# Graph attention layer with layernorm, ReLU input and residual add

A Trainium2 kernel in raw Bass, and a series of changes to it. Each change is traced through the code, then its result is given.

The kernel normalises `x`, projects it to `h` with two extra score columns, and writes the masked softmax weight as `max(R, p)` times a per-source factor `u` folded into `h`. It loops over 4 chunks of 1024 destination nodes, and in each over 16 pairs of source tiles that rotate through 4 slots of `adj_s`, `w_hi` and `w_lo`. The scalar engine takes signs and high parts, the vector engine masks and takes low parts, and the tensor engine accumulates into 8 PSUM banks. Chunks 0 to 2 are evacuated to `y` and finished under the next chunk; the last chunk is finished straight from `ps`, with its residual loaded as `x_end` into slot 0 of `adj_s`. Counting semaphores order every engine and DMA.

## The reference

~~~python
import numpy as np
import jax
import jax.numpy as jnp
def _softmax(x, axis=-1):
    return jax.nn.softmax(x, axis=axis)
def _gelu(x):
    return jax.nn.gelu(x, approximate=True)
def _silu(x):
    return jax.nn.silu(x)
def _sigmoid(x):
    return jax.nn.sigmoid(x)
def _layernorm(x, axis=-1, eps=1e-05):
    m = jnp.mean(x, axis=axis, keepdims=True)
    v = jnp.var(x, axis=axis, keepdims=True)
    return (x - m) / jnp.sqrt(v + eps)
def _scatter_add(tgt, idx, src, axis=0):
    return tgt.at[idx].add(src)
def _segment_sum(src, seg, n):
    return jax.ops.segment_sum(src, seg, n)
kernel_name = 'mk_adj_preln_d1_adj_r2_2b2e38'
def setup_inputs(seed: int=0):
    np.random.seed(seed)
    _w = jnp.asarray
    def _rec_inputs():
        import jax
        import jax.numpy as jnp
        _gk = jax.random.key(seed)
        x = -0.0002928 + 1 * jax.random.normal(jax.random.fold_in(_gk, 1), (4096, 256), jnp.float32)
        _a = jax.random.bernoulli(jax.random.fold_in(_gk, 2), 0.00390625, (4096, 4096))
        adj = _a.astype(jnp.int32)
        return (x, adj)
    x, adj = _rec_inputs()
    def _L0_gnn_setup():
        import jax, jax.numpy as jnp
        import numpy as np
        N = 4096
        IN_F = 256
        OUT_F = 256
        ALPHA = 0.2
        key = jax.random.key(seed)
        k1, k2, k3, k4, k5 = jax.random.split(key, 5)
        inp = jax.random.normal(k1, (N, IN_F), dtype=jnp.float32)
        adj = jax.random.randint(k2, (N, N), 0, 2, dtype=jnp.int32)
        W1 = jax.random.normal(k3, (IN_F, OUT_F), dtype=jnp.float32) * (1.0 / np.sqrt(IN_F))
        b1 = jnp.zeros((OUT_F,), dtype=jnp.float32)
        a = jax.random.normal(k4, (2 * OUT_F,), dtype=jnp.float32) * (1.0 / np.sqrt(2 * OUT_F))
        a1 = a[:OUT_F]
        a2 = a[OUT_F:]
        b2 = jnp.zeros((), dtype=jnp.float32)
        return {'inp': inp, 'adj': adj, 'W1': W1, 'b1': b1, 'a1': a1, 'a2': a2, 'b2': b2}
    _L0_gnn_all = _L0_gnn_setup()
    _L0_gnn_in = {k: v for k, v in _L0_gnn_all.items() if k in ('W1', 'b1', 'a1', 'a2', 'b2')}
    del _L0_gnn_all
    return {'x': x, 'adj': adj, 'L0_gnn_W1': _L0_gnn_in['W1'], 'L0_gnn_b1': _L0_gnn_in['b1'], 'L0_gnn_a1': _L0_gnn_in['a1'], 'L0_gnn_a2': _L0_gnn_in['a2'], 'L0_gnn_b2': _L0_gnn_in['b2']}
def reference(x, adj, L0_gnn_W1, L0_gnn_b1, L0_gnn_a1, L0_gnn_a2, L0_gnn_b2):
    import jax
    import jax.numpy as jnp
    def _L0_gnn_ref(inp, adj, W1, b1, a1, a2, b2):
        import jax, jax.numpy as jnp
        import numpy as np
        N = 4096
        IN_F = 256
        OUT_F = 256
        ALPHA = 0.2
        h = inp @ W1 + b1
        e = jax.nn.leaky_relu((h @ a1)[:, None] + (h @ a2)[None, :] + b2, ALPHA)
        attention = jnp.where(adj > 0, e, jnp.float32(-1000000000000.0))
        attention = jax.nn.softmax(attention, axis=1)
        h_prime = attention @ h
        return jax.nn.elu(h_prime)
    h = jnp.maximum(_layernorm(x, axis=-1), 0.0)
    x = x + _L0_gnn_ref(h, adj, L0_gnn_W1, L0_gnn_b1, L0_gnn_a1, L0_gnn_a2, L0_gnn_b2)
    return x
_drawn_inputs = setup_inputs
def setup_inputs(seed=0):
    import zlib
    import numpy as np
    out = dict(_drawn_inputs(seed))
    spreads = {'L0_gnn_b1': (0.0, 0.1)}
    factors = {}
    for name, (base, spread) in spreads.items():
        noise = np.random.default_rng([zlib.crc32(name.encode()), seed]).standard_normal(out[name].shape)
        drawn = base * np.exp(spread * noise) if base else spread * noise
        out[name] = jnp.asarray(drawn.astype(out[name].dtype))
    for name, factor in factors.items():
        out[name] = (out[name] * factor).astype(out[name].dtype)
    return out
~~~

## The kernel

This version passes the check below.

~~~python
from contextlib import ExitStack
import concourse.bass as bass
from concourse import mybir
P = 128
N = 4096
F = 256
KC = F // P
TILES = N // P
BANKS = 8
CW = BANKS * P
CHUNKS = N // CW
PAIRS = TILES // 2
SLOTS = 4
ROUNDS = PAIRS // SLOTS
GT = 4
GROUPS = TILES // GT
HALF_T = TILES // 2
HW = F + 2
EPS = 1e-5
SLOPE = 0.2
TOP = 70.0
HALF = 4
TINY = 2.0 ** -100
EARLY = 6 * GT
FIRST_ROUND, LAST_ROUND = 0, ROUNDS - 1
def pair_no(ic, r, c):
    return ic * PAIRS + r * SLOTS + c
def source(r, c):
    return r * (2 * SLOTS) + 2 * c
def ahead(ic, r, c, k):
    if c + k < SLOTS:
        return ic, r, c + k
    if r is LAST_ROUND:
        return ic + 1, 0, c + k - SLOTS
    return ic, r + 1, c + k - SLOTS
def at_least(n, least):
    return not isinstance(n, int) or n >= least
def build(nc, adj_t, x, W1, vectors, out):
    fp32, fp32r, i32 = mybir.dt.float32, mybir.dt.float32r, mybir.dt.int32
    ALU, ACT, AX = mybir.AluOpType, mybir.ActivationFunctionType, mybir.AxisListType
    ds = bass.ds
    x_v = x.rearrange("(t p) f -> p t f", p=P)
    out_v = out.rearrange("(t p) f -> p t f", p=P)
    ctx = ExitStack()
    with ctx:
        def sb(name, shape, dt=fp32):
            return ctx.enter_context(nc.sbuf_tensor(name, shape, dt))
        def over(name, shape, dt, host, skip=0):
            return nc.alloc_sbuf_tensor_at(name, shape, dt, offset=nc.lookup_mloc(host).addr + skip)
        def sem(name):
            return ctx.enter_context(nc.semaphore(name))
        hp_hi = sb("hp_hi", [P, TILES, HW], fp32r)
        hp_lo = sb("hp_lo", [P, TILES, HW], fp32r)
        h_raw = over("h_raw", [P, TILES, HW], fp32, hp_lo)
        R = sb("R", [P, N])
        adj_s = sb("adj_s", [P, SLOTS, 2, CW], i32)
        adj_w = adj_s[:, :, :, :].bitcast(fp32)
        w_hi = sb("w_hi", [P, SLOTS, 2, CW], fp32r)
        w_lo = sb("w_lo", [P, SLOTS, 2, CW], fp32r)
        y = sb("y", [P, BANKS, HW])
        e_s = sb("e_s", [P, HALF, F])
        o_s = sb("o_s", [P, BANKS, F])
        x_s = over("x_s", [P, TILES, F], fp32, w_lo)
        xn = over("xn", [P, 2, GT, F], fp32, w_hi, 2 * 2 * CW * 4)
        hnT = over("hnT", [P, 2, KC, GT * P], fp32r, w_hi, 3 * 2 * CW * 4)
        hnT_lo = over("hnT_lo", [P, 2, KC, GT * P], fp32r, w_hi, 2 * CW * 4)
        junk = over("junk", [P, 6, F], fp32, y)
        hsrep = over("hsrep", [P, KC, P], fp32, o_s)
        vec = over("vec", [P, 3 * F + 1], fp32, o_s, KC * P * 4)
        W_lo = over("W_lo", [P, KC, HW], fp32r, o_s, KC * P * 4 + (3 * F + 8) * 4)
        W1x = over("W1x", [P, KC, HW], fp32, y, 6 * F * 4)
        x_end = adj_w[:, 0, :, :].rearrange("p s (b f) -> p (s b) f", f=F)
        e_end = y
        W_hi = sb("W_hi", [P, KC, HW], fp32r)
        b1x = sb("b1x", [P, HW])
        w1a1 = sb("w1a1", [P, KC])
        ident = sb("ident", [P, P])
        ones = sb("ones", [P, P])
        stats = sb("stats", [P, GROUPS, GT, 6])
        mom = sb("mom", [P, GROUPS, 4, GT])
        mean = sb("mean", [P, TILES])
        var = sb("var", [P, TILES])
        std = sb("std", [P, TILES])
        rstd = sb("rstd", [P, TILES])
        shift = sb("shift", [P, TILES])
        eps = sb("eps", [P, 1])
        ba = sb("ba", [P, 2])
        hs = sb("hs", [P, KC, GROUPS])
        hsum = sb("hsum", [P, KC])
        h_sum = sb("h_sum", [P, HW])
        h_tiny = sb("h_tiny", [P, HW], fp32r)
        ones64 = sb("ones64", [P, P], fp32r)
        gm = sb("gm", [P, 8])
        p = sb("p", [P, TILES])
        u = sb("u", [P, TILES])
        s2 = sb("s2", [P, TILES])
        cr = sb("cr", [P, TILES])
        r_row = [sb(f"r_row{k}", [HALF_T, P]) for k in range(2)]
        r_rows = nc.dram_tensor("r_rows", (TILES, P), fp32, kind="Internal").ap()
        cp = sb("cp", [P, TILES])
        rden = sb("rden", [P, BANKS])
        ps = ctx.enter_context(nc.psum_tensor("ps", [P, BANKS, 512], fp32))
        H0 = 2
        T0 = (0, 6)
        RB = (1, 6)
        x_in = [sem(f"x_in{g}") for g in range(GROUPS)]
        w_in = sem("w_in")
        vec_in = sem("vec_in")
        adj_in = [sem(f"adj_in{s}") for s in range(SLOTS)]
        pool_c = sem("pool_c")
        pool_l = sem("pool_l")
        stat_ready = sem("stat_ready")
        rstd_ready = sem("rstd_ready")
        w1x_ready = sem("w1x_ready")
        g3_ready = sem("g3_ready")
        dve_c = sem("dve_c")
        const_ready = sem("const_ready")
        var_ready = sem("var_ready")
        std_ready = sem("std_ready")
        xn_act = sem("xn_act")
        tp_ready = sem("tp_ready")
        hn_ready = sem("hn_ready")
        hn_lo_ready = sem("hn_lo_ready")
        h_ready = sem("h_ready")
        h_kept = sem("h_kept")
        hsrep_ready = sem("hsrep_ready")
        hsum_ps = sem("hsum_ps")
        pmax_ready = sem("pmax_ready")
        pmaxT_ready = sem("pmaxT_ready")
        g1_ready = sem("g1_ready")
        g_ps = sem("g_ps")
        g_ready = sem("g_ready")
        c_ready = sem("c_ready")
        p_ready = sem("p_ready")
        u_ready = sem("u_ready")
        rT_ready = sem("rT_ready")
        r_ready = sem("r_ready")
        r_out = sem("r_out")
        R_in = sem("R_in")
        ones_col = sem("ones_col")
        tiny_ready = sem("tiny_ready")
        prep_done = sem("prep_done")
        eps_ready = sem("eps_ready")
        hp_tile = sem("hp_tile")
        dve_y = sem("dve_y")
        dve_o = sem("dve_o")
        hp_first = sem("hp_first")
        hp_whole = sem("hp_whole")
        hp_pair = sem("hp_pair")
        hp_ready = sem("hp_ready")
        signed = sem("signed")
        masked = sem("masked")
        hi_ready = sem("hi_ready")
        lo_ready = sem("lo_ready")
        pe_done = sem("pe_done")
        bank_done = sem("bank_done")
        evacuated = sem("evacuated")
        y_ready = sem("y_ready")
        e_ready = sem("e_ready")
        xo_in = sem("xo_in")
        x_end_in = sem("x_end_in")
        summed = sem("summed")
        rd_end = sem("rd_end")
        e_end_ready = sem("e_end_ready")
        em_end = sem("em_end")
        elu_end = sem("elu_end")
        o_end = sem("o_end")
        stored = sem("stored")
        stored_end = sem("stored_end")
        block = ctx.enter_context(nc.Block())
        @block.sync
        def _(sp):
            def load_nodes(g):
                sp.dma_start(x_s[:, g * GT:(g + 1) * GT, :], x_v[:, g * GT:(g + 1) * GT, :]).then_inc(x_in[g], 16)
            def load_adj(n, s):
                sp.dma_start(adj_s[:, s, :, :], adj_t[ds(n, 1), :, :, :].rearrange("a p s c -> p (a s) c"))\
                    .then_inc(adj_in[s], 16)
            def load_x(ic):
                sp.dma_start(o_s[:, :, :], x_v[:, ds(ic * BANKS, BANKS), :]).then_inc(xo_in, 16)
            def store(ic, hf):
                sp.wait_ge(summed, ic * 2 + hf + 2)
                sp.dma_start(out_v[:, ds(ic * BANKS + hf * HALF, HALF), :], o_s[:, hf * HALF:(hf + 1) * HALF, :])\
                    .then_inc(stored, 16)
            for g in range(GROUPS):
                load_nodes(g)
                if g == 3:
                    load_adj(0, 0)
            for s in range(1, SLOTS):
                load_adj(s, s)
            def spread(k):
                tiles = slice(k * HALF_T, (k + 1) * HALF_T)
                sp.wait_ge(r_ready, k + 1)
                sp.dma_start(r_rows[tiles, :], r_row[k][:, :]).then_inc(r_out, 16)
                sp.wait_ge(r_out, (k + 1) * 16)
                sp.dma_start(R[:, k * HALF_T * P:(k + 1) * HALF_T * P],
                             r_rows[tiles, :].rearrange("t p -> (t p)").partition_broadcast(P)).then_inc(R_in, 16)
            spread(0)
            spread(1)
            def chunk(ic, first=False, last=False):
                for r in range(ROUNDS):
                    for s in range(SLOTS):
                        n = pair_no(ic, r, s)
                        if not (last and r == LAST_ROUND):
                            sp.wait_ge(lo_ready, n + 1)
                            load_adj(n + SLOTS, s)
                        if not first and r in (2, 3) and s == 0:
                            store(ic - 1, r - 2)
                        if not last and (r, s) == (3, 3):
                            if not first:
                                sp.wait_ge(stored, ic * 32)
                            load_x(ic)
                        if last and (r, s) == (3, 0):
                            sp.wait_ge(lo_ready, n + 1)
                            sp.dma_start(x_end, x_v[:, (CHUNKS - 1) * BANKS:CHUNKS * BANKS, :]).then_inc(x_end_in, 16)
            chunk(0, first=True)
            with sp.Fori(1, CHUNKS - 1) as ic:
                chunk(ic)
            chunk(CHUNKS - 1, last=True)
            for ib in range(BANKS):
                sp.wait_ge(o_end, ib + 1)
                sp.dma_start(out_v[:, (CHUNKS - 1) * BANKS + ib, :], x_end[:, ib, :]).then_inc(stored_end, 16)
            sp.wait_ge(stored, (CHUNKS - 1) * 32)
            sp.wait_ge(stored_end, BANKS * 16)
        @block.gpsimd
        def _(pool):
            pool.memset(ones[:, :], 1.0).then_inc(pool_c, 1)
            pool.memset(ident[:, :], 0.0).then_inc(pool_c, 1)
            pool.wait_ge(pool_c, 2)
            pool.affine_select(out=ident[:, :], in_=ident[:, :], compare_op=ALU.not_equal, fill=1.0, base=0,
                               pattern=[[-1, P]], channel_multiplier=1).then_inc(pool_c, 1)
            links = [0]
            def link(ins):
                links[0] += 1
                ins.then_inc(pool_l, 1)
                pool.wait_ge(pool_l, links[0])
            def moments(g):
                pool.wait_ge(stat_ready, g + 1)
                st, mo = stats[:, g, :, :], mom[:, g, :, :]
                pool.tensor_tensor(mo[:, 0, :], st[:, :, 1], st[:, :, 4], ALU.add)
                pool.tensor_tensor(mo[:, 1, :], st[:, :, 1], st[:, :, 4], ALU.subtract)
                link(pool.tensor_tensor(mo[:, 2, :], st[:, :, 2], st[:, :, 5], ALU.add))
                pool.tensor_scalar(mean[:, g * GT:(g + 1) * GT], mo[:, 0, :], 0.5, None, ALU.mult)
                pool.tensor_tensor(mo[:, 3, :], mo[:, 1, :], mo[:, 1, :], ALU.mult)
                link(pool.tensor_scalar(mo[:, 2, :], mo[:, 2, :], 4.0 / F, None, ALU.mult))
                pool.tensor_tensor(var[:, g * GT:(g + 1) * GT], mo[:, 3, :], mo[:, 2, :], ALU.add).then_inc(var_ready, 1)
            def exponents(g):
                tiles = slice(g * GT, (g + 1) * GT)
                pool.wait_ge(h_kept, 2 * (g + 1))
                pool.tensor_scalar(cr[:, tiles], h_raw[:, tiles, F + 1], gm[:, 3:4], TOP, ALU.add, ALU.min)
                pool.tensor_copy(s2[:, tiles], h_raw[:, tiles, F])
                pool.tensor_scalar(cp[:, tiles], h_raw[:, tiles, F], -(1 - SLOPE), TOP, ALU.mult, ALU.min).then_inc(c_ready, 1)
            for g in range(4):
                moments(g)
            pool.wait_ge(g3_ready, 1)
            for g in range(GROUPS):
                if g + 4 < GROUPS:
                    moments(g + 4)
                exponents(g)
            pool.wait_ge(x_end_in, 16)
            for ib in range(BANKS):
                o = x_end[:, ib, :]
                pool.wait_ge(elu_end, ib + 1)
                pool.tensor_tensor(o, e_end[:, ib, 0:F], o, ALU.add).then_inc(o_end, 1)
        @block.scalar
        def _(act):
            act.dma_start(W1x[:, :, 0:F], W1.rearrange("(c p) f -> p c f", p=P)).then_inc(w_in, 16)
            act.dma_start(vec[:, :], vectors.partition_broadcast(P)).then_inc(vec_in, 16)
            def root(g):
                act.wait_ge(var_ready, g + 1)
                act.activation(std[:, g * GT:(g + 1) * GT], var[:, g * GT:(g + 1) * GT], ACT.Sqrt,
                               scale=0.25, bias=eps[:, 0:1]).then_inc(std_ready, 1)
            def normalise(g):
                act.wait_ge(rstd_ready, g + 1)
                if g >= 2:
                    act.wait_ge(tp_ready, KC * (g - 1))
                for t in range(GT):
                    tile = g * GT + t
                    last = act.activation(xn[:, g % 2, t, :], x_s[:, tile, :], ACT.Identity,
                                          scale=rstd[:, tile:tile + 1], bias=shift[:, tile:tile + 1])
                last.then_inc(xn_act, 1)
            def relu_T(g):
                if g >= 2:
                    act.wait_ge(h_ready, 2 * (g - 1))
                for kc in range(KC):
                    act.wait_ge(tp_ready, KC * g + kc + 1)
                    act.activation(hnT[:, g % 2, kc, :], ps[:, T0[g % 2] + kc, :], ACT.Relu,
                                   accum_out=hs[:, kc, g:g + 1]).then_inc(hn_ready, 1)
            def exp_r(k):
                act.wait_ge(rT_ready, k + 1)
                act.activation(r_row[k][:, :], ps[0:HALF_T, RB[k], 0:P], ACT.Exp).then_inc(r_ready, 1)
            def sign(ic, r, c):
                act.wait_ge(adj_in[c], (ic * ROUNDS + r + 1) * 16)
                act.activation(adj_w[:, c, :, :], adj_s[:, c, :, :], ACT.Sign).then_inc(signed, 1)
            def high(ic, r, c):
                n = pair_no(ic, r, c)
                act.wait_ge(masked, n + 1)
                if at_least(n, SLOTS):
                    act.wait_ge(pe_done, n - SLOTS + 1)
                act.activation(w_hi[:, c, :, :], adj_w[:, c, :, :], ACT.Relu).then_inc(hi_ready, 1)
            act.preload_act_table(ACT.Sqrt)
            act.wait_ge(eps_ready, 1)
            root(0)
            normalise(0)
            root(1)
            normalise(1)
            relu_T(0)
            sign(0, 0, 0)
            for g in range(GROUPS):
                if g == 5:
                    exp_r(0)
                if g + 1 < GROUPS:
                    relu_T(g + 1)
                if g == 0:
                    root(2)
                if g + 2 < GROUPS:
                    normalise(g + 2)
                if g + 3 < GROUPS:
                    root(g + 3)
                if g == 6:
                    act.wait_ge(c_ready, EARLY // GT)
                    act.activation(p[:, 0:EARLY], cp[:, 0:EARLY], ACT.Exp).then_inc(p_ready, 1)
                if g == 7:
                    high(0, 0, 0)
                if g == 2:
                    sign(0, 0, 1)
            exp_r(1)
            act.wait_ge(c_ready, GROUPS)
            act.activation(p[:, EARLY:TILES], cp[:, EARLY:TILES], ACT.Exp).then_inc(p_ready, 1)
            act.wait_ge(g_ready, 1)
            act.activation(u[:, :], s2[:, :], ACT.Exp, bias=gm[:, 4:5]).then_inc(u_ready, 1)
            def hp_begin():
                for jb in range(2):
                    act.activation(hp_hi[:, jb, :], h_raw[:, jb, :], ACT.Copy, scale=u[:, jb:jb + 1]).then_inc(hp_tile, 1)
            def scale_h(r, c):
                for s in range(2):
                    rows = h_raw[:, ds(source(r, c) + s, 1), :]
                    last = act.activation(rows, rows, ACT.Copy, scale=u[:, ds(source(r, c) + s, 1)])
                last.then_inc(hp_whole, 1)
            def round_h(r, c):
                pair = ds(source(r, c), 2)
                act.wait_ge(hp_whole, pair_no(0, r, c))
                act.activation(hp_hi[:, pair, :], h_raw[:, pair, :], ACT.Copy).then_inc(hp_pair, 1)
            def evacuate(ic):
                act.wait_ge(summed, 2 * ic + 1)
                for ib in range(BANKS):
                    if ib < BANKS - 1:
                        act.wait_ge(bank_done, ic * (BANKS - 1) + ib + 1)
                    else:
                        act.wait_ge(pe_done, ic * PAIRS + PAIRS)
                    act.activation(y[:, ib, :], ps[:, ib, 0:HW], ACT.Copy).then_inc(evacuated, 1)
            def exp_y(ic, hf, js):
                for j in js:
                    ib = hf * HALF + j
                    act.activation(e_s[:, j, :].unsqueeze(1), y[:, ds(ib, 1), 0:F], ACT.Exp,
                                   scale=rden[:, ds(ib, 1)]).then_inc(e_ready, 1)
            def round_of(ic, r, first, last):
                inner = r is not FIRST_ROUND and r is not LAST_ROUND
                for c in range(SLOTS):
                    if first and not (r is LAST_ROUND and c == SLOTS - 1):
                        round_h(*ahead(ic, r, c, 1)[1:])
                    if first and not (r is LAST_ROUND and c >= SLOTS - 2):
                        scale_h(*ahead(ic, r, c, 2)[1:])
                    if inner and c == 1 and not first:
                        act.wait_ge(y_ready, ic)
                        act.wait_ge(summed, (ic - 1) * 2 + r)
                    if not (first and r is FIRST_ROUND and c == 0):
                        high(ic, r, c)
                    if r is FIRST_ROUND and c == 0 and not first:
                        evacuate(ic - 1)
                    if not (last and r is LAST_ROUND and c >= SLOTS - 2):
                        sign(*ahead(ic, r, c, 2))
                    if inner and not first and c in (1, 2):
                        exp_y(ic - 1, r - 1, (2 * c - 2, 2 * c - 1))
            def chunk(ic, first=False, last=False):
                round_of(ic, FIRST_ROUND, first, last)
                with act.Fori(1, ROUNDS - 1) as r:
                    round_of(ic, r, first, last)
                round_of(ic, LAST_ROUND, first, last)
            act.wait_ge(ones_col, 1)
            act.wait_ge(u_ready, 1)
            hp_begin()
            scale_h(0, 1)
            chunk(0, first=True)
            with act.Fori(1, CHUNKS - 1) as ic:
                chunk(ic)
            chunk(CHUNKS - 1, last=True)
            for ib in range(BANKS):
                act.wait_ge(rd_end, ib + 1)
                act.activation(e_end[:, ib, 0:F], ps[:, ib, 0:F], ACT.Exp, scale=rden[:, ib:ib + 1]).then_inc(e_end_ready, 1)
        @block.tensor
        def _(pe):
            def transposes(g, u):
                pe.wait_ge(xn_act, g + 1)
                for kc in range(KC):
                    if at_least(g, 2):
                        pe.wait_ge(hn_lo_ready, (g - 2) * KC + kc + 1)
                    for t in range(GT):
                        last = pe.transpose(ps[:, T0[u] + kc, t * P:(t + 1) * P], xn[:, u, t, kc * P:(kc + 1) * P],
                                            ident[:, :])
                    last.then_inc(tp_ready, 1)
            def project(g, u):
                pe.wait_ge(hn_lo_ready, g * KC + KC)
                for t in range(GT):
                    if at_least(g, 1) and t % (GT // 2) == 0:
                        pe.wait_ge(h_kept, 2 * g - 1 + t // (GT // 2))
                    acc, node = ps[:, H0 + t, 0:HW], slice(t * P, (t + 1) * P)
                    for kc in range(KC):
                        pe.matmul(acc, hnT[:, u, kc, node], W_hi[:, kc, :], start=kc == 0, stop=False)
                        pe.matmul(acc, hnT[:, u, kc, node], W_lo[:, kc, :], start=False, stop=False)
                        last = pe.matmul(acc, hnT_lo[:, u, kc, node], W_hi[:, kc, :], start=False, stop=kc == KC - 1)
                    if t % (GT // 2) == GT // 2 - 1:
                        last.then_inc(h_ready, 1)
            pe.wait_ge(pool_c, 3)
            transposes(0, 0)
            pe.wait_ge(const_ready, 1)
            transposes(1, 1)
            project(0, 0)
            transposes(2, 0)
            project(1, 1)
            transposes(3, 1)
            project(2, 0)
            def turn_r(k):
                pe.wait_ge(c_ready, (k + 1) * HALF_T // GT)
                pe.transpose(ps[0:HALF_T, RB[k], 0:P], cr[:, k * HALF_T:(k + 1) * HALF_T], ident[:, :]).then_inc(rT_ready, 1)
            for k in range(2, GROUPS // 2):
                transposes(2 * k, 0)
                project(2 * k - 1, 1)
                transposes(2 * k + 1, 1)
                project(2 * k, 0)
                if k == 2:
                    turn_r(0)
                    pe.wait_ge(r_ready, 1)
            project(GROUPS - 1, 1)
            pe.wait_ge(hsrep_ready, 1)
            for kc in range(KC):
                last = pe.matmul(ps[:, 0, 0:F], hsrep[:, kc, :], W1x[:, kc, 0:F], start=kc == 0, stop=kc == KC - 1)
            last.then_inc(hsum_ps, 1)
            pe.wait_ge(pmax_ready, 1)
            pe.transpose(ps[0:1, 1, 0:P], gm[:, 0:1], ident[:, :]).then_inc(pmaxT_ready, 1)
            turn_r(1)
            pe.wait_ge(g1_ready, 1)
            pe.matmul(ps[:, H0, 0:1], ones[0:1, 0:P], gm[0:1, 1:2], start=True, stop=True).then_inc(g_ps, 1)
            def start_sum(ib):
                pe.matmul(ps[:, ib, 0:HW], ones64[:, :], h_tiny[:, :], start=True, stop=False)
            def pair(ic, m, b, first, begin=False):
                n = ic * PAIRS + m
                for part, w in ((0, w_hi), (1, w_lo)):
                    pe.wait_ge((hi_ready, lo_ready)[part], n + 1)
                    for s in range(2):
                        if first and part == 0:
                            if begin:
                                pe.wait_ge(hp_first, s + 1)
                            else:
                                pe.wait_ge(hp_ready, m)
                        hh = hp_hi[:, ds(2 * m + s, 1), :]
                        hl = hp_lo[:, ds(2 * m + s, 1), :]
                        for ib in range(BANKS):
                            acc = ps[:, ib, 0:HW].unsqueeze(1)
                            block_w = w[:, b, s, ib * P:(ib + 1) * P]
                            if begin and part == 0 and s == 0 and not first:
                                pe.wait_ge(evacuated, (ic - 1) * BANKS + ib + 1)
                                start_sum(ib)
                            last = pe.matmul(acc, block_w, hh, start=False, stop=False)
                            if part == 0:
                                pe.matmul(acc, block_w, hl, start=False, stop=False)
                last.then_inc(pe_done, 1)
            def last_pair(ic, m, b, first):
                pe.wait_ge(lo_ready, ic * PAIRS + m + 1)
                if first:
                    pe.wait_ge(hp_ready, m)
                for ib in range(BANKS):
                    acc = ps[:, ib, 0:HW].unsqueeze(1)
                    col = slice(ib * P, (ib + 1) * P)
                    for s in range(2):
                        hh = hp_hi[:, ds(2 * m + s, 1), :]
                        hl = hp_lo[:, ds(2 * m + s, 1), :]
                        pe.matmul(acc, w_hi[:, b, s, col], hh, start=False, stop=False)
                        pe.matmul(acc, w_hi[:, b, s, col], hl, start=False, stop=False)
                        last = pe.matmul(acc, w_lo[:, b, s, col], hh, start=False, stop=s == 1)
                    if ib < BANKS - 1:
                        last.then_inc(bank_done, 1)
                last.then_inc(pe_done, 1)
            def chunk(ic, first=False):
                for b in range(SLOTS):
                    pair(ic, b, b, first, begin=b == 0)
                with pe.Fori(1, ROUNDS - 1) as r:
                    for b in range(SLOTS):
                        pair(ic, r * SLOTS + b, b, first)
                for b in range(SLOTS - 1):
                    pair(ic, PAIRS - SLOTS + b, b, first)
                last_pair(ic, PAIRS - 1, SLOTS - 1, first)
            pe.wait_ge(prep_done, 1)
            pe.wait_ge(r_ready, 2)
            for ib in range(BANKS):
                start_sum(ib)
            chunk(0, first=True)
            with pe.Fori(1, CHUNKS) as ic:
                chunk(ic)
        @block.vector
        def _(dve):
            links = [0]
            def link(ins):
                links[0] += 1
                ins.then_inc(dve_c, 1)
                dve.wait_ge(dve_c, links[0])
            dve.sem_inc(summed, 1)
            dve.memset(eps[:, :], EPS).then_inc(eps_ready, 1)
            def statistics(g):
                dve.wait_ge(x_in[g], 16)
                for t in range(GT):
                    last = dve.bn_stats(stats[:, g, t, :], x_s[:, g * GT + t, :])
                last.then_inc(stat_ready, 1)
            def invert(g):
                tiles = slice(g * GT, (g + 1) * GT)
                dve.wait_ge(std_ready, g + 1)
                link(dve.reciprocal(rstd[:, tiles], std[:, tiles]))
                dve.scalar_tensor_tensor(shift[:, tiles], mean[:, tiles], -1.0, rstd[:, tiles], ALU.mult, ALU.mult)\
                    .then_inc(rstd_ready, 1)
            def low_T(g):
                if g >= 2:
                    dve.wait_ge(h_ready, 2 * (g - 1))
                for kc in range(KC):
                    dve.wait_ge(hn_ready, KC * g + kc + 1)
                    dve.scalar_tensor_tensor(hnT_lo[:, g % 2, kc, :], ps[:, T0[g % 2] + kc, :], 0.0,
                                             hnT[:, g % 2, kc, :].bitcast(fp32), ALU.max, ALU.subtract)\
                        .then_inc(hn_lo_ready, 1)
            def keep_h(g):
                for hf in range(2):
                    dve.wait_ge(h_ready, 2 * g + hf + 1)
                    t0 = hf * GT // 2
                    dve.tensor_tensor(h_raw[:, g * GT + t0:g * GT + t0 + GT // 2, :], ps[:, H0 + t0:H0 + t0 + GT // 2, 0:HW],
                                      b1x[:, :].unsqueeze(1).broadcast_to([P, GT // 2, HW]), ALU.add).then_inc(h_kept, 1)
            def weights():
                dve.wait_ge(w_in, 16)
                dve.wait_ge(vec_in, 16)
                dve.tensor_copy(b1x[:, 0:F], vec[:, 2 * F:3 * F])
                dve.memset(b1x[:, F:HW], 0.0)
                for kc in range(KC):
                    for a, dst in ((0, w1a1[:, kc:kc + 1]), (1, W1x[:, kc, F:F + 1])):
                        last = dve.tensor_tensor_reduce(out=junk[:, 2 * kc + a, :], in0=W1x[:, kc, 0:F], in1=vec[:, a * F:(a + 1) * F],
                                                        scale=1.0, scalar=0.0, op0=ALU.mult, op1=ALU.add, accum_out=dst)
                link(last)
                for kc in range(KC):
                    last = dve.tensor_scalar(W1x[:, kc, F + 1:HW], w1a1[:, kc:kc + 1], 1 - SLOPE, None, ALU.mult)
                last.then_inc(w1x_ready, 1)
            def split_weights():
                dve.wait_ge(w1x_ready, 1)
                link(dve.tensor_copy(W_hi[:, :, :], W1x[:, :, :]))
                dve.tensor_tensor(W_lo[:, :, :], W1x[:, :, :], W_hi[:, :, :].bitcast(fp32), ALU.subtract).then_inc(const_ready, 1)
            def scalars():
                for a in range(2):
                    last = dve.tensor_tensor_reduce(out=junk[:, 4 + a, :], in0=vec[:, 2 * F:3 * F], in1=vec[:, a * F:(a + 1) * F], scale=1.0,
                                                    scalar=0.0, op0=ALU.mult, op1=ALU.add, accum_out=ba[:, a:a + 1])
                link(last)
                link(dve.tensor_tensor(gm[:, 6:7], ba[:, 0:1], ba[:, 1:2], ALU.add))
                dve.tensor_scalar(gm[:, 3:4], gm[:, 6:7], vec[:, 3 * F:3 * F + 1], 1 - SLOPE, ALU.add, ALU.mult).then_inc(g3_ready, 1)
            def mask(ic, r, c):
                n = pair_no(ic, r, c)
                dve.wait_ge(signed, n + 1)
                for s in range(2):
                    sgn = adj_w[:, c, s, :]
                    last = dve.scalar_tensor_tensor(sgn, R[:, ds(ic * CW, CW)], p[:, ds(source(r, c) + s, 1)], sgn,
                                                    ALU.max, ALU.mult)
                last.then_inc(masked, 1)
            def low(ic, r, c):
                n = pair_no(ic, r, c)
                dve.wait_ge(hi_ready, n + 1)
                if at_least(n, SLOTS):
                    dve.wait_ge(pe_done, n - SLOTS + 1)
                dve.scalar_tensor_tensor(w_lo[:, c, :, :], adj_w[:, c, :, :], 0.0, w_hi[:, c, :, :].bitcast(fp32),
                                         ALU.max, ALU.subtract).then_inc(lo_ready, 1)
            statistics(0)
            statistics(1)
            invert(0)
            weights()
            invert(1)
            split_weights()
            low_T(0)
            statistics(2)
            scalars()
            statistics(3)
            for g in range(GROUPS):
                if 0 < g < GROUPS - 2:
                    invert(g + 2)
                if g + 1 < GROUPS:
                    low_T(g + 1)
                if g == 0:
                    invert(2)
                if g + 4 < GROUPS:
                    statistics(g + 4)
                if g == 4:
                    dve.wait_ge(pool_c, 3)
                    dve.memset(h_sum[:, F:F + 1], float(N))
                    link(dve.memset(h_sum[:, F + 1:HW], 0.0))
                    dve.tensor_scalar(ones64[:, :], ones[:, :], 1.0 / 64, None, ALU.mult)
                if g == 7:
                    dve.wait_ge(hn_ready, GROUPS * KC)
                    link(dve.reduce_sum(hsum[:, :], hs[:, :, :], AX.X))
                    for kc in range(KC):
                        last = dve.tensor_scalar(hsrep[:, kc, :], ones[:, :], hsum[:, kc:kc + 1], None, ALU.mult)
                    last.then_inc(hsrep_ready, 1)
                    dve.wait_ge(p_ready, 1)
                    dve.wait_ge(R_in, 16)
                    mask(0, 0, 0)
                keep_h(g)
            dve.wait_ge(h_kept, 2 * GROUPS)
            dve.reduce_max(gm[:, 0:1], h_raw[:, :, F], AX.X).then_inc(pmax_ready, 1)
            dve.wait_ge(pmaxT_ready, 1)
            dve.reduce_max(gm[0:1, 1:2], ps[0:1, 1, 0:P], AX.X).then_inc(g1_ready, 1)
            dve.wait_ge(c_ready, GROUPS)
            dve.wait_ge(pmax_ready, 1)
            dve.memset(h_raw[:, :, F], 1.0)
            dve.memset(h_raw[:, :, F + 1], 0.0).then_inc(ones_col, 1)
            dve.wait_ge(hsum_ps, 1)
            link(dve.scalar_tensor_tensor(h_sum[:, 0:F], b1x[:, 0:F], float(N), ps[:, 0, 0:F], ALU.mult, ALU.add))
            dve.wait_ge(g_ps, 1)
            dve.tensor_scalar(gm[:, 4:5], ps[:, H0, 0:1], -1.0, None, ALU.mult).then_inc(g_ready, 1)
            dve.tensor_scalar(h_tiny[:, :], h_sum[:, :], TINY, None, ALU.mult).then_inc(tiny_ready, 1)
            rest = slice(P // 2, P)
            dve.wait_ge(tiny_ready, 1)
            dve.scalar_tensor_tensor(h_tiny[rest, :], h_sum[rest, :], TINY, h_tiny[rest, :].bitcast(fp32),
                                     ALU.mult, ALU.subtract).then_inc(prep_done, 1)
            def invert_y(ic):
                dve.wait_ge(evacuated, ic * BANKS + BANKS)
                dve.reciprocal(rden[:, :], y[:, :, F]).then_inc(y_ready, 1)
            def output(ic, hf):
                k = ic * 2 + hf
                dve.wait_ge(e_ready, (k + 1) * HALF)
                dve.tensor_scalar(e_s[:, :, :], e_s[:, :, :], 1.0, -1.0, ALU.min, ALU.add).then_inc(dve_y, 1)
                dve.wait_ge(dve_y, k + 1)
                for j in range(HALF):
                    ib = hf * HALF + j
                    last = dve.scalar_tensor_tensor(e_s[:, j, :].unsqueeze(1), y[:, ds(ib, 1), 0:F], rden[:, ds(ib, 1)],
                                                    e_s[:, j, :].unsqueeze(1), ALU.mult, ALU.max)
                last.then_inc(dve_o, 1)
                dve.wait_ge(xo_in, ic * 16 + 16)
                dve.wait_ge(dve_o, k + 1)
                o = o_s[:, ds(hf * HALF, HALF), :]
                dve.tensor_tensor(o, e_s[:, :, :], o, ALU.add).then_inc(summed, 1)
            def low_h(r, c):
                pair = ds(source(r, c), 2)
                dve.wait_ge(hp_pair, pair_no(0, r, c))
                dve.tensor_tensor(hp_lo[:, pair, :], h_raw[:, pair, :], hp_hi[:, pair, :].bitcast(fp32), ALU.subtract)\
                    .then_inc(hp_ready, 1)
            def round_of(ic, r, first, last):
                inner = r is not FIRST_ROUND and r is not LAST_ROUND
                for c in range(SLOTS):
                    end = last and r is LAST_ROUND
                    if not (end and c == SLOTS - 1):
                        mask(*ahead(ic, r, c, 1))
                    low(ic, r, c)
                    if first and not (r is LAST_ROUND and c == SLOTS - 1):
                        low_h(*ahead(ic, r, c, 1)[1:])
                    if r is FIRST_ROUND and c == 3 and not first:
                        invert_y(ic - 1)
                    if inner and c == 3 and not first:
                        output(ic - 1, r - 1)
                    if first and r is LAST_ROUND and c == 0:
                        dve.wait_ge(R_in, 32)
            def chunk(ic, first=False, last=False):
                round_of(ic, FIRST_ROUND, first, last)
                with dve.Fori(1, ROUNDS - 1) as r:
                    round_of(ic, r, first, last)
                round_of(ic, LAST_ROUND, first, last)
            for jb in range(2):
                dve.wait_ge(hp_tile, jb + 1)
                dve.scalar_tensor_tensor(hp_lo[:, jb, :], h_raw[:, jb, :], u[:, jb:jb + 1], hp_hi[:, jb, :].bitcast(fp32),
                                         ALU.mult, ALU.subtract).then_inc(hp_first, 1)
            dve.wait_ge(p_ready, 2)
            chunk(0, first=True)
            with dve.Fori(1, CHUNKS - 1) as ic:
                chunk(ic)
            chunk(CHUNKS - 1, last=True)
            def begin_end(ib):
                if ib < BANKS - 1:
                    dve.wait_ge(bank_done, (CHUNKS - 1) * (BANKS - 1) + ib + 1)
                else:
                    dve.wait_ge(pe_done, CHUNKS * PAIRS)
                dve.reciprocal(rden[:, ib:ib + 1], ps[:, ib, F:F + 1]).then_inc(rd_end, 1)
            dve.wait_ge(summed, 2 * CHUNKS - 1)
            begin_end(0)
            for ib in range(BANKS):
                if ib + 1 < BANKS:
                    begin_end(ib + 1)
                e = e_end[:, ib, 0:F]
                dve.wait_ge(e_end_ready, ib + 1)
                dve.tensor_scalar(e, e, 1.0, -1.0, ALU.min, ALU.add).then_inc(em_end, 1)
                dve.wait_ge(em_end, ib + 1)
                dve.scalar_tensor_tensor(e, ps[:, ib, 0:F], rden[:, ib:ib + 1], e, ALU.mult, ALU.max).then_inc(elu_end, 1)
def kernel(x, adj, L0_gnn_W1, L0_gnn_b1, L0_gnn_a1, L0_gnn_a2, L0_gnn_b2):
    import numpy as np
    import concourse.bacc as bacc
    from concourse.bass_utils import run_bass_kernel_spmd
    tiles = np.asarray(adj).reshape(CHUNKS, CW, PAIRS, 2, P).transpose(0, 2, 4, 3, 1)
    arrays = {
        "adj_t": np.ascontiguousarray(tiles.reshape(CHUNKS * PAIRS, P, 2, CW)),
        "x": np.ascontiguousarray(x),
        "W1": np.ascontiguousarray(L0_gnn_W1),
        "vectors": np.concatenate([np.ravel(a) for a in (L0_gnn_a1, L0_gnn_a2, L0_gnn_b1, L0_gnn_b2)]),
    }
    nc = bacc.Bacc("TRN2", target_bir_lowering=False, num_devices=1)
    args = [nc.dram_tensor(name, a.shape, mybir.dt.from_np(a.dtype), kind="ExternalInput").ap()
            for name, a in arrays.items()]
    out = nc.dram_tensor("out", (N, F), mybir.dt.float32, kind="ExternalOutput").ap()
    build(nc, *args, out)
    r = run_bass_kernel_spmd(nc, [arrays], core_ids=[0])
    return r.results[0]["out"]
~~~

## The check

Each version is built for the chip and then run in the instruction-level simulator with its race detector on. The run must end, and the outputs must be finite and agree with the reference within bounds. A version can fail by a data race (a PSUM bank conflict among them), a semaphore race, a deadlock, NaN or inf, wrong values, a read of memory that it has not written, or a refusal by the build. The simulator fills memory that was never written with NaN and refuses most reads of bytes that still belong to an earlier tile.

## Change 1, to the kernel above

~~~diff
--- before.py
+++ after.py
@@ -165,6 +165,7 @@
         em_end = sem("em_end")
         elu_end = sem("elu_end")
         o_end = sem("o_end")
+        o_last = sem("o_last")
         stored = sem("stored")
         stored_end = sem("stored_end")
         block = ctx.enter_context(nc.Block())
@@ -217,7 +218,10 @@
                 chunk(ic)
             chunk(CHUNKS - 1, last=True)
             for ib in range(BANKS):
-                sp.wait_ge(o_end, ib + 1)
+                if ib < BANKS - 1:
+                    sp.wait_ge(o_end, ib + 1)
+                else:
+                    sp.wait_ge(o_last, 1)
                 sp.dma_start(out_v[:, (CHUNKS - 1) * BANKS + ib, :], x_end[:, ib, :]).then_inc(stored_end, 16)
             sp.wait_ge(stored, (CHUNKS - 1) * 32)
             sp.wait_ge(stored_end, BANKS * 16)
@@ -257,7 +261,7 @@
                     moments(g + 4)
                 exponents(g)
             pool.wait_ge(x_end_in, 16)
-            for ib in range(BANKS):
+            for ib in range(BANKS - 1):
                 o = x_end[:, ib, :]
                 pool.wait_ge(elu_end, ib + 1)
                 pool.tensor_tensor(o, e_end[:, ib, 0:F], o, ALU.add).then_inc(o_end, 1)
@@ -464,38 +468,41 @@
                             if part == 0:
                                 pe.matmul(acc, block_w, hl, start=False, stop=False)
                 last.then_inc(pe_done, 1)
-            def last_pair(ic, m, b, first):
-                pe.wait_ge(lo_ready, ic * PAIRS + m + 1)
+            def last_pairs(ic, m, b, first, n):
+                pe.wait_ge(lo_ready, ic * PAIRS + m + n)
                 if first:
-                    pe.wait_ge(hp_ready, m)
+                    pe.wait_ge(hp_ready, m + n - 1)
                 for ib in range(BANKS):
                     acc = ps[:, ib, 0:HW].unsqueeze(1)
                     col = slice(ib * P, (ib + 1) * P)
-                    for s in range(2):
-                        hh = hp_hi[:, ds(2 * m + s, 1), :]
-                        hl = hp_lo[:, ds(2 * m + s, 1), :]
-                        pe.matmul(acc, w_hi[:, b, s, col], hh, start=False, stop=False)
-                        pe.matmul(acc, w_hi[:, b, s, col], hl, start=False, stop=False)
-                        last = pe.matmul(acc, w_lo[:, b, s, col], hh, start=False, stop=s == 1)
+                    for k in range(n):
+                        for s in range(2):
+                            hh = hp_hi[:, ds(2 * (m + k) + s, 1), :]
+                            hl = hp_lo[:, ds(2 * (m + k) + s, 1), :]
+                            end = k == n - 1 and s == 1
+                            pe.matmul(acc, w_hi[:, b + k, s, col], hh, start=False, stop=False)
+                            pe.matmul(acc, w_hi[:, b + k, s, col], hl, start=False, stop=False)
+                            last = pe.matmul(acc, w_lo[:, b + k, s, col], hh, start=False, stop=end)
                     if ib < BANKS - 1:
                         last.then_inc(bank_done, 1)
-                last.then_inc(pe_done, 1)
-            def chunk(ic, first=False):
+                last.then_inc(pe_done, n)
+            def chunk(ic, first=False, tail=1):
                 for b in range(SLOTS):
                     pair(ic, b, b, first, begin=b == 0)
                 with pe.Fori(1, ROUNDS - 1) as r:
                     for b in range(SLOTS):
                         pair(ic, r * SLOTS + b, b, first)
-                for b in range(SLOTS - 1):
+                for b in range(SLOTS - tail):
                     pair(ic, PAIRS - SLOTS + b, b, first)
-                last_pair(ic, PAIRS - 1, SLOTS - 1, first)
+                last_pairs(ic, PAIRS - tail, SLOTS - tail, first, tail)
             pe.wait_ge(prep_done, 1)
             pe.wait_ge(r_ready, 2)
             for ib in range(BANKS):
                 start_sum(ib)
             chunk(0, first=True)
-            with pe.Fori(1, CHUNKS) as ic:
+            with pe.Fori(1, CHUNKS - 1) as ic:
                 chunk(ic)
+            chunk(CHUNKS - 1, tail=2)
         @block.vector
         def _(dve):
             links = [0]
@@ -687,6 +694,10 @@
                 dve.tensor_scalar(e, e, 1.0, -1.0, ALU.min, ALU.add).then_inc(em_end, 1)
                 dve.wait_ge(em_end, ib + 1)
                 dve.scalar_tensor_tensor(e, ps[:, ib, 0:F], rden[:, ib:ib + 1], e, ALU.mult, ALU.max).then_inc(elu_end, 1)
+                if ib == BANKS - 1:
+                    o = x_end[:, ib, :]
+                    dve.wait_ge(elu_end, BANKS)
+                    dve.tensor_tensor(o, e, o, ALU.add).then_inc(o_last, 1)
 def kernel(x, adj, L0_gnn_W1, L0_gnn_b1, L0_gnn_a1, L0_gnn_a2, L0_gnn_b2):
     import numpy as np
     import concourse.bacc as bacc
~~~

The change runs the last two pairs of the final chunk bank by bank in `last_pairs`, and moves the last bank's residual add from the pool engine to the vector engine, signalled by `o_last`. Two things are to be checked: whether `pe_done` and `bank_done` reach every count their waiters expect, and whether the vector engine's read of `x_end` is ordered after the load that signals `x_end_in`.

In the final chunk `pair` runs 4 + 8 + 2 = 14 pairs, each raising `pe_done` by 1, and `last.then_inc(pe_done, n)` adds 2. The total is 4 × 16 = 64, which `begin_end(7)` waits for. The last `high` and `low` need 63 - 4 + 1 = 60, reached by plain `pair` calls, so `lo_ready` gets to the 64 that `last_pairs` needs. `bank_done` rises 7 per chunk, 28 in all, against waits of 22 to 28. Both counts hold.

`x_end` is slot 0 of `adj_s`, and the sync engine's load of it raises `x_end_in`. `pool.wait_ge(x_end_in, 16)` takes that count, and the pool's `o_end` goes on to the sync engine. The vector engine reaches its new add through `summed`, `bank_done`, `pe_done`, `e_end_ready`, `em_end` and `elu_end`. Those are raised by matmuls, by exponentials of `ps` and by its own work, none of which waits for that load. `elu_end` at 8 vouches for `e`, not for `x_end`. `dve.tensor_tensor(o, e, o, ALU.add)` therefore reads bank 7 unordered with the DMA's write: a data race.

Verdict: it fails with a data race.

Result: the version failed with a data race.

~~~text
RaceCondition: Single-core race (core 0)
READ(adj_s) without proper synchronization with prior op WRITE(adj_s) that updates x_end_in to 16, but this READ only waited on x_end_in >= 0. The prior op is SDMA packets on HWDGE queue of SP (qSPDynamicHW) engines 0,1,2,3,4,5,6,7,8,9,10,11,12,13,14,15 (#85 on engine 0).
Prior Instruction I-321 :  SP DMACopy wait:S[lo_ready]>=61 out=[dt.float32@adj_s_set:[[8192, 128], [256, 8], [1, 256]]] in=[dt.float32@x_set+786432:[[256, 128], [32768, 8], [1, 256]]] queue=qSPDynamicHW mode=Copy oob_is_err=True cce_op=AluOpType.bypass single_packet=False ant_dge_precooked=True  update:S[x_end_in]+=16
[cut]
~~~

## Change 2, to the kernel above

~~~diff
--- before.py
+++ after.py
@@ -165,6 +165,7 @@
         em_end = sem("em_end")
         elu_end = sem("elu_end")
         o_end = sem("o_end")
+        o_last = sem("o_last")
         stored = sem("stored")
         stored_end = sem("stored_end")
         block = ctx.enter_context(nc.Block())
@@ -217,7 +218,10 @@
                 chunk(ic)
             chunk(CHUNKS - 1, last=True)
             for ib in range(BANKS):
-                sp.wait_ge(o_end, ib + 1)
+                if ib < BANKS - 1:
+                    sp.wait_ge(o_end, ib + 1)
+                else:
+                    sp.wait_ge(o_last, 1)
                 sp.dma_start(out_v[:, (CHUNKS - 1) * BANKS + ib, :], x_end[:, ib, :]).then_inc(stored_end, 16)
             sp.wait_ge(stored, (CHUNKS - 1) * 32)
             sp.wait_ge(stored_end, BANKS * 16)
@@ -257,7 +261,7 @@
                     moments(g + 4)
                 exponents(g)
             pool.wait_ge(x_end_in, 16)
-            for ib in range(BANKS):
+            for ib in range(BANKS - 1):
                 o = x_end[:, ib, :]
                 pool.wait_ge(elu_end, ib + 1)
                 pool.tensor_tensor(o, e_end[:, ib, 0:F], o, ALU.add).then_inc(o_end, 1)
@@ -464,38 +468,41 @@
                             if part == 0:
                                 pe.matmul(acc, block_w, hl, start=False, stop=False)
                 last.then_inc(pe_done, 1)
-            def last_pair(ic, m, b, first):
-                pe.wait_ge(lo_ready, ic * PAIRS + m + 1)
+            def last_pairs(ic, m, b, first, n):
+                pe.wait_ge(lo_ready, ic * PAIRS + m + n)
                 if first:
-                    pe.wait_ge(hp_ready, m)
+                    pe.wait_ge(hp_ready, m + n - 1)
                 for ib in range(BANKS):
                     acc = ps[:, ib, 0:HW].unsqueeze(1)
                     col = slice(ib * P, (ib + 1) * P)
-                    for s in range(2):
-                        hh = hp_hi[:, ds(2 * m + s, 1), :]
-                        hl = hp_lo[:, ds(2 * m + s, 1), :]
-                        pe.matmul(acc, w_hi[:, b, s, col], hh, start=False, stop=False)
-                        pe.matmul(acc, w_hi[:, b, s, col], hl, start=False, stop=False)
-                        last = pe.matmul(acc, w_lo[:, b, s, col], hh, start=False, stop=s == 1)
+                    for k in range(n):
+                        for s in range(2):
+                            hh = hp_hi[:, ds(2 * (m + k) + s, 1), :]
+                            hl = hp_lo[:, ds(2 * (m + k) + s, 1), :]
+                            end = k == n - 1 and s == 1
+                            pe.matmul(acc, w_hi[:, b + k, s, col], hh, start=False, stop=False)
+                            pe.matmul(acc, w_hi[:, b + k, s, col], hl, start=False, stop=False)
+                            last = pe.matmul(acc, w_lo[:, b + k, s, col], hh, start=False, stop=end)
                     if ib < BANKS - 1:
                         last.then_inc(bank_done, 1)
-                last.then_inc(pe_done, 1)
-            def chunk(ic, first=False):
+                last.then_inc(pe_done, n)
+            def chunk(ic, first=False, tail=1):
                 for b in range(SLOTS):
                     pair(ic, b, b, first, begin=b == 0)
                 with pe.Fori(1, ROUNDS - 1) as r:
                     for b in range(SLOTS):
                         pair(ic, r * SLOTS + b, b, first)
-                for b in range(SLOTS - 1):
+                for b in range(SLOTS - tail):
                     pair(ic, PAIRS - SLOTS + b, b, first)
-                last_pair(ic, PAIRS - 1, SLOTS - 1, first)
+                last_pairs(ic, PAIRS - tail, SLOTS - tail, first, tail)
             pe.wait_ge(prep_done, 1)
             pe.wait_ge(r_ready, 2)
             for ib in range(BANKS):
                 start_sum(ib)
             chunk(0, first=True)
-            with pe.Fori(1, CHUNKS) as ic:
+            with pe.Fori(1, CHUNKS - 1) as ic:
                 chunk(ic)
+            chunk(CHUNKS - 1, tail=2)
         @block.vector
         def _(dve):
             links = [0]
@@ -678,6 +685,7 @@
                     dve.wait_ge(pe_done, CHUNKS * PAIRS)
                 dve.reciprocal(rden[:, ib:ib + 1], ps[:, ib, F:F + 1]).then_inc(rd_end, 1)
             dve.wait_ge(summed, 2 * CHUNKS - 1)
+            dve.wait_ge(x_end_in, 16)
             begin_end(0)
             for ib in range(BANKS):
                 if ib + 1 < BANKS:
@@ -687,6 +695,10 @@
                 dve.tensor_scalar(e, e, 1.0, -1.0, ALU.min, ALU.add).then_inc(em_end, 1)
                 dve.wait_ge(em_end, ib + 1)
                 dve.scalar_tensor_tensor(e, ps[:, ib, 0:F], rden[:, ib:ib + 1], e, ALU.mult, ALU.max).then_inc(elu_end, 1)
+                if ib == BANKS - 1:
+                    o = x_end[:, ib, :]
+                    dve.wait_ge(elu_end, BANKS)
+                    dve.tensor_tensor(o, e, o, ALU.add).then_inc(o_last, 1)
 def kernel(x, adj, L0_gnn_W1, L0_gnn_b1, L0_gnn_a1, L0_gnn_a2, L0_gnn_b2):
     import numpy as np
     import concourse.bacc as bacc
~~~

The change runs the final chunk's last two pairs bank by bank in `last_pairs`, moves the last bank's residual add to the vector engine under `o_last`, and makes that engine wait on `x_end_in`. Two things are to be checked: whether the load behind `x_end_in` can finish without vector work placed after that wait, and whether `pe_done`, raised by `n`, is never ahead of the matmuls it reports.

The sync engine issues the `x_end` load in the final chunk at round 3, slot 0, after `store(2, 1)` and a wait for `lo_ready` 60 + 1 = 61. That store needs `summed` 7: the initial `dve.sem_inc(summed, 1)` plus six `output` calls, the last in round 2 of chunk 3. `lo_ready` 61 comes from `low` in round 3, `c` = 0. Both stand in `chunk(CHUNKS - 1, last=True)`, ahead of the new wait, so the load finishes without later vector work.

`last_pairs` waits for `lo_ready` 48 + 14 + 2 = 64, so slots 2 and 3 are filled. Until its end `pe_done` stands at 48 + 14 = 62. The increment of 2 sits on bank 7's matmul with `k` = 1 and `s` = 1. The Trainium skill's page "TensorE: Matmul & The Clock Gate" states that matmuls complete in program order, so 64 is never early.

The vector add on bank 7 follows `x_end_in` 16 and `elu_end` 8, the pool stops at bank 6, and the last store waits for `o_last`. Every access to `x_end` is ordered.

Verdict: it passes the check.

Result: the version passed the check.

## Change 3, on top of change 2

~~~diff
--- before.py
+++ after.py
@@ -500,9 +500,8 @@
             for ib in range(BANKS):
                 start_sum(ib)
             chunk(0, first=True)
-            with pe.Fori(1, CHUNKS - 1) as ic:
+            with pe.Fori(1, CHUNKS) as ic:
                 chunk(ic)
-            chunk(CHUNKS - 1, tail=2)
         @block.vector
         def _(dve):
             links = [0]
~~~

The change puts the final chunk back into the tensor engine's `Fori` loop, so every chunk ends with `last_pairs` at the default `tail=1`. Two things are to be checked: whether `bank_done` and `pe_done` still reach the counts that `begin_end` waits for in the final chunk, and whether `pair` and `last_pairs` together cover each of that chunk's pairs exactly once.

After `chunk(0, first=True)`, `pe.Fori(1, CHUNKS)` runs `ic` = 1, 2, 3. In every chunk `last_pairs` has `n` = 1: it raises `bank_done` once on each of banks 0 to 6 and `pe_done` by 1 on bank 7. That gives 4 × 7 = 28 `bank_done` against final waits of 22 to 28. With 15 `pair` calls, `pe_done` gains 16 per chunk, 64 in all, the count `begin_end(7)` waits for. Each increment in `last_pairs` sits on its bank's final matmul, so both counts arrive and are true.

In the final chunk `pair` takes `m` = 0 to 3, the inner loop with `r` = 1, 2 takes 4 to 11, and `range(SLOTS - tail)` takes 12, 13, 14. `last_pairs` takes `m` = 15 from slot 3, where `high` and `low` put it, after `lo_ready` 48 + 15 + 1 = 64. `range(n)` gives `k` = 0 alone, with `end` true at `s` = 1, so each pair enters each bank once.

The vector add on bank 7 still follows `dve.wait_ge(x_end_in, 16)` and `elu_end` 8, and the pool still stops at bank 6.

Verdict: it passes the check.

Result: the version passed the check.
